# A change to a kernel

A Trainium2 kernel in Tile. Each change is traced through the code before it is run; then its result is given, and at the end why.

## The inputs

The reference program's inputs, by name, type and shape:

~~~text
x: float32 [2, 64, 64, 128]
L0_conv_w_qkv: float32 [128, 384]
L0_conv_pos_emb_h: float32 [127, 32]
L0_conv_pos_emb_w: float32 [127, 32]
L1_conv_norm_a: float32 [128]
L1_conv_norm_b: float32 [128]
L1_conv_Wl: float32 [128, 128]
L1_conv_bl: float32 [128]
L1_conv_Wr: float32 [128, 128]
L1_conv_br: float32 [128]
L1_conv_Wlg: float32 [128, 128]
L1_conv_blg: float32 [128]
L1_conv_Wrg: float32 [128, 128]
L1_conv_brg: float32 [128]
L1_conv_Wog: float32 [128, 128]
L1_conv_bog: float32 [128]
L1_conv_on_a: float32 [128]
L1_conv_on_b: float32 [128]
L1_conv_Wo: float32 [128, 128]
L1_conv_bo: float32 [128]
L2_attn_Wq: float32 [128, 128]
L2_attn_bq: float32 [128]
L2_attn_Wk: float32 [128, 128]
L2_attn_bk: float32 [128]
L2_attn_Wv: float32 [128, 128]
L2_attn_bv: float32 [128]
L2_attn_Wu: float32 [128, 256]
L2_attn_bu: float32 [256]
L2_attn_pos_w: float32 [4095]
L2_attn_ln_gamma: float32 [256]
L2_attn_ln_beta: float32 [256]
L2_attn_Wf: float32 [256, 128]
L2_attn_bf: float32 [128]
L2_ffn_gate_w: float32 [64, 128]
L2_ffn_gate_b: float32 [64]
L2_ffn_weight1: float32 [64, 129, 512]
L2_ffn_weight2: float32 [64, 513, 128]
L3_attn_Wq: float32 [128, 128]
L3_attn_bq: float32 [128]
L3_attn_Wk: float32 [128, 128]
L3_attn_bk: float32 [128]
L3_attn_Wv: float32 [128, 128]
L3_attn_bv: float32 [128]
L3_ffn_router_w: float32 [128, 8]
L3_ffn_router_b: float32 [8]
L3_ffn_expert_w: float32 [8, 128, 128]
L3_ffn_expert_b: float32 [8, 128]
~~~

## The kernel

This version passes the check below. Parts that the changes do not touch are left out, as marked.

~~~python
from contextlib import ExitStack
import concourse.bass as bass
import concourse.tile as tile
from concourse import mybir
from concourse.masks import make_identity, make_upper_triangular
from concourse._compat import with_exitstack
F32 = mybir.dt.float32
AF = mybir.ActivationFunctionType
ALU = mybir.AluOpType
AX = mybir.AxisListType
PSUM = bass.MemoryType.PSUM
P = 128
B = 2
S = 64
L = S * S
NC = L // P
C = 128
NH = 4
HD = C // NH
GROUP = 4
E1 = 64
FF = 512
E2 = 8
def row_bcast(v: bass.AP, n: int) -> bass.AP:
    return bass.AP(tensor=v.tensor, offset=v.offset, ap=[[0, P], [1, n]])
def column(v: bass.AP) -> bass.AP:
    return v.rearrange("(p o) -> p o", o=1)
class Net:
    def __init__(self, ctx, tc, ins, out):
        self.tc, self.nc = tc, tc.nc
        self.ins, self.out = ins, out
        nc = self.nc
        self.const = ctx.enter_context(tc.tile_pool(name="const", bufs=1))
        self.small = ctx.enter_context(tc.tile_pool(name="small", bufs=4))
        self.x = self.const.tile([P, B * NC, C], F32, tag="x", name="x")
        src = ins["x"].rearrange("b h w c -> (b h w) c").rearrange("(g p) c -> p g c", p=P)
        for g in range(0, B * NC, 8):
            nc.sync.dma_start(out=self.x[:, g : g + 8, :], in_=src[:, g : g + 8, :])
        self.ident = self.const.tile([P, P], F32, tag="ident", name="ident")
        make_identity(nc, self.ident)
        g4 = self.small.tile([P, C // GROUP], F32, tag="g4", name="g4")
        nc.vector.tensor_reduce(
            g4, self.ident.rearrange("p (g k) -> p g k", k=GROUP), AX.X, ALU.add
        )
        self.gmat = self.const.tile([P, C], F32, tag="gmat", name="gmat")
        nc.vector.tensor_scalar(
            self.gmat.rearrange("p (g k) -> p g k", k=GROUP),
            g4.unsqueeze(2).broadcast_to([P, C // GROUP, GROUP]),
            1.0 / GROUP,
            None,
            ALU.mult,
        )
    def load(self, pool, name, shape, src):
        t = pool.tile(shape, F32, tag=name, name=name)
        self.nc.sync.dma_start(out=t, in_=src)
        return t
    def load_T(self, pool, ps, name, src, rows, cols):
        nc = self.nc
        raw = self.small.tile([P, P], F32, tag="rawT", name=f"{name}_raw")
        nc.sync.dma_start(out=raw[:rows, :cols], in_=src)
        pt = ps.tile([P, 512], F32, tag="misc", name=f"{name}_ps")
        nc.tensor.transpose(pt[:cols, :rows], raw[:rows, :cols], self.ident[:rows, :rows])
        t = pool.tile([cols, rows], F32, tag=name, name=name)
        nc.scalar.copy(t, pt[:cols, :rows])
        return t
    def rstd(self, out, var, eps, n):
        nc = self.nc
        v = self.small.tile([P, n], F32, tag=f"rs_v{n}", name="rs_v")
        nc.vector.tensor_scalar(v, var, eps, None, ALU.add)
        s = self.small.tile([P, n], F32, tag=f"rs_s{n}", name="rs_s")
        nc.scalar.activation(s, v, AF.Sqrt)
        r = self.small.tile([P, n], F32, tag=f"rs_r{n}", name="rs_r")
        nc.vector.reciprocal(r, s)
        q = self.small.tile([P, n], F32, tag=f"rs_q{n}", name="rs_q")
        nc.vector.tensor_tensor(q, r, r, ALU.mult)
        nc.vector.tensor_tensor(q, q, v, ALU.mult)
        nc.vector.tensor_scalar(q, q, -0.5, 1.5, ALU.mult, ALU.add)
        nc.vector.tensor_tensor(out, r, q, ALU.mult)
    def group_stats(self, ps, b, xT=None):
        nc = self.nc
        st = self.small.tile([P, NC // 4, 6], F32, tag="gst", name=f"gst{b}")
        for g in range(NC // 4):
            pt = ps.tile([P, 512], F32, tag="misc", name=f"gt{b}_{g}")
            for i in range(4):
                nc.tensor.transpose(
                    pt[:, i * P : (i + 1) * P], self.x[:, b * NC + 4 * g + i, :], self.ident
                )
            nc.vector.bn_stats(st[:, g, :], pt)
            if xT is not None:
                nc.scalar.copy(xT[:, g * 512 : (g + 1) * 512], pt)
        mv = self.small.tile([P, 2], F32, tag="gmv", name=f"gmv{b}")
        nc.vector.bn_aggr(mv, st)
        pm = ps.tile([P, 512], F32, tag="misc", name=f"gpm{b}")
        nc.tensor.matmul(pm[:, 0:1], lhsT=self.gmat, rhs=mv[:, 0:1], start=True, stop=True)
        gm = self.small.tile([P, 1], F32, tag="gm", name=f"gm{b}")
        nc.vector.tensor_copy(gm, pm[:, 0:1])
        d = self.small.tile([P, 1], F32, tag="gd", name=f"gd{b}")
        nc.vector.tensor_tensor(d, mv[:, 0:1], gm, ALU.subtract)
        v = self.small.tile([P, 1], F32, tag="gv", name=f"gv{b}")
        nc.vector.scalar_tensor_tensor(v, d, d, mv[:, 1:2], ALU.mult, ALU.add)
        pv = ps.tile([P, 512], F32, tag="misc", name=f"gpv{b}")
        nc.tensor.matmul(pv[:, 0:1], lhsT=self.gmat, rhs=v, start=True, stop=True)
        gr = self.small.tile([P, 1], F32, tag="gr", name=f"gr{b}")
        self.rstd(gr, pv[:, 0:1], 1e-5, 1)
        return gm, gr
    def ln_stats(self, src, n, eps, tag):
        nc = self.nc
        mv = self.small.tile([P, n, 2], F32, tag=f"lmv{n}", name=f"mv_{tag}")
        for i in range(n):
            st = self.small.tile([P, 6], F32, tag="lst", name=f"st_{tag}{i}")
            nc.vector.bn_stats(st, src[:, i, :])
            nc.vector.bn_aggr(mv[:, i, :], st)
        r = self.small.tile([P, n], F32, tag=f"lr{n}", name=f"r_{tag}")
        self.rstd(r, mv[:, :, 1], eps, n)
        return mv, r
    def normalize(self, out, src, mv, r, i):
        self.nc.vector.tensor_scalar(
            out, src, mv[:, i, 0:1], r[:, i : i + 1], ALU.subtract, ALU.mult
        )
    def ln_T(self, pool, ps, b, xnT, tag, add_back=False):
        nc = self.nc
        mv, r = self.ln_stats(self.x[:, b * NC : (b + 1) * NC, :], NC, 1e-5, f"{tag}{b}")
        for g in range(NC // 4):
            pt = ps.tile([P, 512], F32, tag="misc", name=f"{tag}t{b}_{g}")
            xn = pool.tile([P, 4, C], F32, tag="xn", name=f"{tag}xn{b}_{g}", bufs=2)
# ... lines 126 to 133 left out
    def softmax_rows(self, ap, ps, tag, operands, scale):
        nc = self.nc
        sx = ap.tile([P, L], F32, tag="sx", name=f"sx{tag}", bufs=2)
        mx = self.small.tile([P, 8], F32, tag="mx", name=f"mx{tag}")
        for kb in range(8):
            sc = ps.tile([P, 512], F32, tag="sc", name=f"sc{tag}_{kb}", bufs=3)
# ... lines 140 to 150 left out
        neg = self.small.tile([P, 1], F32, tag="neg", name=f"neg{tag}")
        nc.vector.tensor_reduce(neg, mx, AX.X, ALU.max, negate=True)
        rs = self.small.tile([P, 2], F32, tag="rs", name=f"rs{tag}")
        for h in range(2):
            half = sx[:, h * (L // 2) : (h + 1) * (L // 2)]
            nc.scalar.activation(half, half, AF.Exp, bias=neg, accum_out=rs[:, h : h + 1])
        ri = self.small.tile([P, 1], F32, tag="ri", name=f"ri{tag}", bufs=8)
        nc.vector.tensor_tensor(ri, rs[:, 0:1], rs[:, 1:2], ALU.add)
        nc.vector.reciprocal(ri, ri)
        return sx, ri
    def transposed_probs(self, ap, ps, tag, sx, kb):
        nc = self.nc
        pt = ps.tile([P, 4, P], F32, tag="pt", name=f"pt{tag}_{kb}", bufs=2)
        for i in range(4):
            k0 = kb * 512 + i * P
            nc.tensor.transpose(pt[:, i, :], sx[:, k0 : k0 + P], self.ident)
        pr = ap.tile([P, 4, P], F32, tag="pr", name=f"pr{tag}_{kb}", bufs=3)
        if kb % 2:
            nc.vector.tensor_copy(pr, pt)
        else:
            nc.scalar.copy(pr, pt)
        return pr
    def layer0(self):
        nc, tc, ins = self.nc, self.tc, self.ins
        with ExitStack() as st:
            wp = st.enter_context(tc.tile_pool(name="l0w", bufs=1))
            ap = st.enter_context(tc.tile_pool(name="l0a", bufs=1))
            ps = st.enter_context(tc.tile_pool(name="l0p", bufs=2, space=PSUM))
            w = self.load(wp, "wqkv", [P, 3 * C], ins["L0_conv_w_qkv"])
            phT = self.load_T(wp, ps, "phT", ins["L0_conv_pos_emb_h"], 2 * S - 1, HD)
            pwT = self.load_T(wp, ps, "pwT", ins["L0_conv_pos_emb_w"], 2 * S - 1, HD)
            ka = ap.tile([P, L], F32, tag="ka", name="ka")
            for lo in (0, 32):
                nc.vector.tensor_copy(
                    ka[32:64, lo * S : (lo + 32) * S].rearrange("p (x y) -> p x y", y=S),
                    self.ident[32:64, 32:64].unsqueeze(2).broadcast_to([32, 32, S]),
                )
            nc.vector.tensor_copy(
                ka[64:128, :].rearrange("p (x y) -> p x y", y=S),
                self.ident[64:128, 64:128].unsqueeze(1).broadcast_to([S, S, S]),
            )
            for b in range(B):
                xT = ap.tile([P, L], F32, tag="xT", name=f"l0xT{b}", bufs=2)
                gm, gr = self.group_stats(ps, b, xT)
                nc.vector.tensor_scalar(xT, xT, gm, gr, ALU.subtract, ALU.mult)
                v = ap.tile([P, NC, C], F32, tag="v", name=f"l0v{b}", bufs=2)
                for g in range(NC // 4):
                    pv = ps.tile([P, 4, C], F32, tag="misc", name=f"l0pv{b}_{g}")
                    for i in range(4):
                        nc.tensor.matmul(
                            pv[:, i, :],
                            lhsT=xT[:, (4 * g + i) * P : (4 * g + i + 1) * P],
                            rhs=w[:, 2 * C :],
                            start=True,
                            stop=True,
                        )
                    nc.scalar.copy(v[:, 4 * g : 4 * g + 4, :], pv)
                for h in range(NH):
                    self.l0_head(ap, ps, b, h, xT, w, phT, pwT, ka, v)
    def l0_head(self, ap, ps, b, h, xT, w, phT, pwT, ka, v):
        nc = self.nc
        t = f"l0_{b}_{h}"
        hs = slice(h * HD, (h + 1) * HD)
        qa = ap.tile([P, 2, L], F32, tag="qa", name=f"qa{t}")
        for blk in range(8):
            cols = slice(blk * 512, (blk + 1) * 512)
            pq = ps.tile([P, 512], F32, tag="misc", name=f"pq{t}_{blk}")
            nc.tensor.matmul(pq[:HD], lhsT=w[:, hs], rhs=xT[:, cols], start=True, stop=True)
            nc.scalar.copy(qa[:HD, 0, cols], pq[:HD])
            nc.vector.tensor_copy(qa[:HD, 1, cols], pq[:HD])
            pk = ps.tile([P, 512], F32, tag="misc", name=f"pk{t}_{blk}")
            nc.tensor.matmul(
                pk[:HD],
                lhsT=w[:, C + h * HD : C + (h + 1) * HD],
                rhs=xT[:, cols],
                start=True,
                stop=True,
            )
            nc.scalar.activation(ka[:HD, cols], pk[:HD], AF.Copy, scale=float(HD) ** -0.5)
        for g in range(8):
            pw = ps.tile([P, 8, S], F32, tag="misc", name=f"pw{t}_{g}")
# ... lines 232 to 243 left out
            ph = ps.tile([P, 8, S], F32, tag="misc", name=f"ph{t}_{g}")
# ... lines 245 to 256 left out
        for q4 in range(NC // 4):
            oT = ps.tile([P, 4, P], F32, tag="oT", name=f"oT{t}_{q4}", bufs=1)
# ... lines 259 to 282 left out
            os = ap.tile([HD, 4, P], F32, tag="os", name=f"os{t}_{q4}", bufs=2)
            nc.scalar.copy(os, oT[:HD])
            po = ps.tile([P, 4, HD], F32, tag="misc", name=f"po{t}_{q4}")
# ... lines 286 to 292 left out
    def layer1(self):
        nc, tc, ins = self.nc, self.tc, self.ins
        with ExitStack() as st:
            wp = st.enter_context(tc.tile_pool(name="l1w", bufs=1))
            ps = st.enter_context(tc.tile_pool(name="l1p", bufs=3, space=PSUM))
            big = st.enter_context(tc.tile_pool(name="l1b", bufs=1))
            names = ("l", "r", "lg", "rg", "og")
            wcat = wp.tile([P, 5 * C], F32, tag="wcat", name="wcat")
            bcat = wp.tile([P, 5 * C], F32, tag="bcat", name="bcat")
# ... lines 302 to 312 left out
            xnT = big.tile([P, B * L], F32, tag="a", name="l1xnT")
            with tc.tile_pool(name="l1y", bufs=2) as yp:
                for b in range(B):
                    gm, gr = self.group_stats(ps, b)
                    pb = ps.tile([P, 512], F32, tag="misc", name=f"l1pb{b}")
# ... lines 318 to 325 left out
                    gb = yp.tile([P, 2, C], F32, tag="gb", name=f"l1gb{b}")
                    nc.vector.tensor_copy(gb.rearrange("p i c -> p (i c)"), pb[:, : 2 * C])
                    for g in range(4):
                        ch = b * NC + 8 * g
                        y = yp.tile([P, 8, C], F32, tag="y", name=f"l1y{b}_{g}")
# ... lines 331 to 340 left out
                        for half in range(2):
                            pt = ps.tile([P, 512], F32, tag="misc", name=f"l1pt{b}_{g}_{half}")
# ... lines 343 to 352 left out
            lr = big.tile([P, 2, C, S], F32, tag="lr", name="lr")
            gate = big.tile([P, S, C], F32, tag="gate", name="gate")
            with tc.tile_pool(name="l1t", bufs=3) as tp:
                for j in range(S):
                    rows = xnT[:, j::S]
                    p1 = ps.tile([P, 512], F32, tag="misc", name=f"l1p1_{j}")
                    nc.tensor.matmul(p1, lhsT=rows, rhs=wcat[:, :512], start=True, stop=True)
                    p2 = ps.tile([P, C], F32, tag="og", name=f"l1p2_{j}")
                    nc.tensor.matmul(p2, lhsT=rows, rhs=wcat[:, 512:], start=True, stop=True)
                    t = tp.tile([P, 5 * C], F32, tag="t", name=f"l1t{j}")
# ... lines 363 to 372 left out
            tri = big.tile([P, S, C], F32, tag="a", name="tri")
            for d8 in range(C // 8):
                pt = ps.tile([P, 8, S], F32, tag="misc", name=f"l1tri{d8}")
# ... lines 376 to 392 left out
            yT = big.tile([P, B * S, S], F32, tag="lr", name="l1yT")
            for g in range(S // 8):
# ... lines 395 to 406 left out
                for half in range(2):
                    j0 = 8 * g + 4 * half
                    pt = ps.tile([P, 4, P], F32, tag="misc", name=f"l1yt{g}_{half}")
# ... lines 410 to 415 left out
            for g in range(B * NC // 4):
                pt = ps.tile([P, 4, C], F32, tag="misc", name=f"l1o{g}")
# ... lines 418 to 431 left out
    def layer2_attn(self):
        nc, tc, ins = self.nc, self.tc, self.ins
        pos_w = ins["L2_attn_pos_rev"]
        with ExitStack() as st:
            wp = st.enter_context(tc.tile_pool(name="l2w", bufs=1))
            ap = st.enter_context(tc.tile_pool(name="l2a", bufs=1))
            ps = st.enter_context(tc.tile_pool(name="l2p", bufs=2, space=PSUM))
            flip = wp.tile([P, P], F32, tag="flip", name="flip")
# ... lines 440 to 449 left out
            toe = wp.tile([P, L], F32, tag="toe", name="toe")
            with tc.tile_pool(name="l2r", bufs=1) as rp:
                rev = rp.tile([P, L], F32, tag="rev", name="rev")
# ... lines 453 to 456 left out
                for g in range(L // 512):
                    cols = slice(g * 512, (g + 1) * 512)
                    pf = ps.tile([P, 512], F32, tag="misc", name=f"l2flip{g}")
                    nc.tensor.matmul(pf, lhsT=flip, rhs=rev[:, cols], start=True, stop=True)
                    nc.scalar.copy(toe[:, cols], pf)
            late = wp.tile([P, P], F32, tag="late", name="late")
            nc.vector.tensor_copy(late, toe[:, 0:1].broadcast_to([P, P]))
            tri = wp.tile([P, P], F32, tag="tri", name="tri")
# ... lines 465 to 479 left out
            for b in range(B):
                xnT = ap.tile([P, L], F32, tag="xnT", name=f"l2xnT{b}")
                self.ln_T(ap, ps, b, xnT, "l2", add_back=True)
                qT = ap.tile([P, L], F32, tag="qT", name=f"l2qT{b}")
                kT = ap.tile([P, L], F32, tag="kT", name=f"l2kT{b}")
                v = ap.tile([P, NC, C], F32, tag="v", name=f"l2v{b}")
                for g in range(L // 512):
                    cols = slice(g * 512, (g + 1) * 512)
                    for dst, wt, bt in ((qT, wq, bq), (kT, wk, bk)):
                        pq = ps.tile([P, 512], F32, tag="misc", name=f"l2pq{b}_{g}")
                        nc.tensor.matmul(pq, lhsT=wt, rhs=xnT[:, cols], start=True, stop=True)
                        nc.scalar.activation(dst[:, cols], pq, AF.Silu, bias=bt)
                    pv = ps.tile([P, 4, C], F32, tag="misc", name=f"l2pv{b}_{g}")
                    for i in range(4):
                        n = 4 * g + i
                        nc.tensor.matmul(
                            pv[:, i, :],
                            lhsT=xnT[:, n * P : (n + 1) * P],
                            rhs=wv,
# ... lines 499 to 502 left out
                    nc.vector.tensor_tensor(
                        vs, pv, bv.unsqueeze(1).broadcast_to([P, 4, C]), ALU.add
                    )
                    nc.scalar.activation(vs, vs, AF.Silu)
                suf = ap.tile([P, C], F32, tag="suf", name=f"suf{b}")
                nc.vector.memset(suf, 0.0)
                for qb in range(L // 512 - 1, -1, -1):
                    selfT = self.l2_scores(ap, ps, b, qb, qT, kT, v, tri)
                    pos = self.l2_positions(ps, b, qb, v, toe, late, suf)
                    self.l2_output(ap, ps, b, qb, selfT, pos, xnT, wu, bu, lg, lb, wf, bf)
    def l2_scores(self, ap, ps, b, qb, qT, kT, v, tri):
        nc = self.nc
        nk = 4 * qb + 4
        q0 = qb * 512
        av = ps.tile([P, 512], F32, tag="av", name=f"l2av{b}_{qb}", bufs=1)
        root = float(HD) ** -0.5
        def scores(k):
            off = max(0, k - 4 * qb) * P
            out = []
            for pair in range(2):
                t = f"{b}_{qb}_{k}_{pair}"
                sc = ps.tile([P, 2, 512], F32, tag="sc", name=f"l2sc{t}")
                for i in range(2):
                    h = 2 * pair + i
                    hs = slice(h * HD, (h + 1) * HD)
                    nc.tensor.matmul(
                        sc[:, i, off:],
                        lhsT=kT[hs, k * P : (k + 1) * P],
                        rhs=qT[hs, q0 + off : q0 + 512],
                        start=True,
                        stop=True,
                    )
                es = ap.tile([P, 2, 512], F32, tag="es", name=f"l2es{t}", bufs=6)
                part = es[:, :, off:]
                nc.scalar.activation(part, sc[:, :, off:], AF.Square, scale=root)
                nc.scalar.activation(part, part, AF.Silu)
                if k >= 4 * qb:
                    diag = es[:, :, off : off + P]
                    nc.vector.tensor_tensor(
                        diag, diag, tri.unsqueeze(1).broadcast_to([P, 2, P]), ALU.mult
                    )
                out.append(es)
            return k, off, out
        def values(k, off, out):
            for h in range(NH):
                hs = slice(h * HD, (h + 1) * HD)
                nc.tensor.matmul(
                    av[hs, off:],
                    lhsT=v[:, k, hs],
                    rhs=out[h // 2][:, h % 2, off:],
                    start=(k == 0),
                    stop=(k == nk - 1),
                )
        ahead = scores(0)
        for k in range(1, nk):
            now, ahead = ahead, scores(k)
            values(*now)
        values(*ahead)
        selfT = ap.tile([P, 512], F32, tag="selfT", name=f"l2sT{b}_{qb}", bufs=2)
        nc.vector.tensor_copy(selfT, av)
        return selfT
    def l2_positions(self, ps, b, qb, v, toe, late, suf):
        nc = self.nc
        pos = ps.tile([P, 4, C], F32, tag="pos", name=f"l2pos{b}_{qb}", bufs=1)
        for i in range(3, -1, -1):
            n = 4 * qb + i
            last = n == NC - 1
            for k in range(n + 1):
# ... lines 571 to 577 left out
            if not last:
                nc.tensor.matmul(pos[:, i, :], lhsT=late, rhs=suf, start=False, stop=True)
            nc.vector.tensor_tensor(suf, suf, v[:, n, :], ALU.add)
        return pos
    def l2_output(self, ap, ps, b, qb, selfT, pos, xnT, wu, bu, lg, lb, wf, bf):
        nc = self.nc
        t = f"{b}_{qb}"
        a = ap.tile([P, 4, 2 * C], F32, tag="cat", name=f"l2a{t}", bufs=2)
        nc.vector.tensor_copy(a[:, :, C:], pos)
        pt = ps.tile([P, 4, C], F32, tag="misc", name=f"l2st{t}")
# ... lines 588 to 595 left out
        u = ap.tile([P, 4, 2 * C], F32, tag="u", name=f"l2u{t}")
        for half in range(2):
            pu = ps.tile([P, 2, 2 * C], F32, tag="misc", name=f"l2pu{t}_{half}")
# ... lines 599 to 614 left out
        aT = ap.tile([P, 2, 512], F32, tag="aT", name=f"l2aT{t}")
        for k in range(2):
            pa = ps.tile([P, 4, P], F32, tag="misc", name=f"l2pa{t}_{k}")
# ... lines 618 to 620 left out
        po = ps.tile([P, 4, C], F32, tag="misc", name=f"l2po{t}")
# ... lines 622 to 630 left out
        o = ap.tile([P, 4, C], F32, tag="o", name=f"l2o{t}")
        nc.vector.tensor_tensor(o, po, bf.unsqueeze(1).broadcast_to([P, 4, C]), ALU.add)
        n0 = b * NC + 4 * qb
        xs = self.x[:, n0 : n0 + 4, :].rearrange("p i c -> p (i c)")
# ... lines 635 to 637 left out
    def layer2_ffn(self):
        nc, tc, ins = self.nc, self.tc, self.ins
        EG = 4
        with ExitStack() as st:
            wp = st.enter_context(tc.tile_pool(name="f2w", bufs=1))
            ap = st.enter_context(tc.tile_pool(name="f2a", bufs=1))
            ps = st.enter_context(tc.tile_pool(name="f2p", bufs=3, space=PSUM))
            ws = st.enter_context(tc.tile_pool(name="f2s", bufs=4))
            gwT = self.load_T(wp, ps, "gwT", ins["L2_ffn_gate_w"], E1, C)
            gb = wp.tile([P, 1], F32, tag="gb", name="f2gb")
            b2 = wp.tile([P, C], F32, tag="b2", name="f2b2")
# ... lines 649 to 652 left out
            b1 = wp.tile([E1, FF], F32, tag="b1", name="f2b1")
            nc.sync.dma_start(out=b1, in_=ins["L2_ffn_weight1"][:, C, :])
            b1T = wp.tile([P, FF // P, E1], F32, tag="b1T", name="f2b1T")
            for c in range(FF // P):
                pt = ps.tile([P, 512], F32, tag="misc", name=f"f2b1_{c}")
# ... lines 658 to 661 left out
            xn = ap.tile([P, B * NC, C], F32, tag="xn_all", name="f2xn")
            pr = ap.tile([P, L], F32, tag="pr", name="f2pr")
            for b in range(B):
                rows = slice(b * E1, (b + 1) * E1)
                mv, r = self.ln_stats(self.x[:, b * NC : (b + 1) * NC, :], NC, 1e-5, f"f2{b}")
                for g in range(NC // 4):
                    pt = ps.tile([P, 512], F32, tag="misc", name=f"f2t{b}_{g}")
# ... lines 669 to 675 left out
                    xT = ap.tile([P, 512], F32, tag="xT", name=f"f2xT{b}_{g}", bufs=2)
                    nc.scalar.copy(xT, pt)
                    pl = ps.tile([P, 512], F32, tag="misc", name=f"f2l{b}_{g}")
# ... lines 679 to 682 left out
            neg = self.small.tile([P, 1], F32, tag="neg", name="f2neg")
            nc.vector.tensor_reduce(neg, pr, AX.X, ALU.max, negate=True)
            sm = self.small.tile([P, 1], F32, tag="f2sm", name="f2sm")
# ... lines 686 to 688 left out
            m8 = self.small.tile([P, 8], F32, tag="m8", name="f2m8")
            nc.vector.max(m8, pr)
            rest = ap.tile([P, L], F32, tag="rest", name="f2rest")
            nc.vector.match_replace(out=rest, in_to_replace=m8, in_values=pr, imm_value=0.0)
            nc.vector.tensor_tensor(pr, pr, rest, ALU.subtract)
            prT = ap.tile([P, NC, P], F32, tag="rest", name="f2prT")
            for g in range(NC // 4):
                pt = ps.tile([P, 4, P], F32, tag="misc", name=f"f2prT{g}")
# ... lines 697 to 700 left out
            pool = wp.tile([P, B, E1], F32, tag="pool", name="f2pool")
            for b in range(B):
                pp = ps.tile([P, 512], F32, tag="misc", name=f"f2pp{b}")
# ... lines 704 to 712 left out
            NF = FF // P
            ph = ps.tile([P, E1, NF, B], F32, tag="ph", name="f2ph", bufs=1)
            w1 = ins["L2_ffn_weight1"]
            for g in range(E1 // EG):
                wt = ws.tile([P, EG, FF], F32, tag="w1", name=f"f2w1_{g}")
# ... lines 718 to 729 left out
            hid = wp.tile([P, E1, NF, B], F32, tag="hid", name="f2hid")
# ... lines 731 to 737 left out
            po = ps.tile([P, B, E1], F32, tag="po", name="f2po", bufs=1)
            w2 = ins["L2_ffn_weight2"]
            for g in range(E1 // EG):
                wt = ws.tile([P, EG, NF, C], F32, tag="w2", name=f"f2w2_{g}")
# ... lines 742 to 755 left out
            oT = wp.tile([P, P], F32, tag="oT", name="f2oT")
            nc.scalar.copy(oT, po.rearrange("p b e -> p (b e)"))
            pt = ps.tile([P, 512], F32, tag="misc", name="f2ot")
            nc.tensor.transpose(pt[:, :P], oT, self.ident)
            eo = wp.tile([P, C], F32, tag="eo", name="f2eo")
            nc.vector.tensor_tensor(eo, pt[:, :C], b2, ALU.add)
            for b in range(B):
                rows = slice(b * E1, (b + 1) * E1)
                for g in range(NC // 4):
                    pt = ps.tile([P, 4, C], F32, tag="misc", name=f"f2y{b}_{g}")
# ... lines 766 to 776 left out
    def layer3_attn(self):
        nc, tc, ins = self.nc, self.tc, self.ins
        with ExitStack() as st:
            wp = st.enter_context(tc.tile_pool(name="l3w", bufs=1))
            ap = st.enter_context(tc.tile_pool(name="l3a", bufs=1))
            ps = st.enter_context(tc.tile_pool(name="l3p", bufs=2, space=PSUM))
# ... lines 783 to 788 left out
            for b in range(B):
                xnT = ap.tile([P, L], F32, tag="xnT", name=f"l3xnT{b}")
                self.ln_T(ap, ps, b, xnT, "l3")
                qT = ap.tile([P, L], F32, tag="qT", name=f"l3qT{b}")
                kT = ap.tile([P, L], F32, tag="kT", name=f"l3kT{b}")
                v = ap.tile([P, NC, C], F32, tag="v", name=f"l3v{b}")
                for g in range(L // 512):
                    cols = slice(g * 512, (g + 1) * 512)
                    for dst, wt, bt in ((qT, wqT, bq), (kT, wkT, bk)):
                        pq = ps.tile([P, 512], F32, tag="misc", name=f"l3pq{b}_{g}")
                        nc.tensor.matmul(pq, lhsT=wt, rhs=xnT[:, cols], start=True, stop=True)
                        nc.scalar.activation(dst[:, cols], pq, AF.Identity, bias=bt)
                    pv = ps.tile([P, 4, C], F32, tag="misc", name=f"l3pv{b}_{g}")
# ... lines 802 to 816 left out
                for q in range(NC):
# ... lines 818 to 828 left out
                    o = ps.tile([P, C], F32, tag="oT", name=f"o{t}", bufs=1)
# ... lines 830 to 841 left out
    def layer3_ffn(self):
        nc, tc, ins = self.nc, self.tc, self.ins
        G = B * NC
        with ExitStack() as st:
            wp = st.enter_context(tc.tile_pool(name="f3w", bufs=1))
            ap = st.enter_context(tc.tile_pool(name="f3a", bufs=1))
            ps = st.enter_context(tc.tile_pool(name="f3p", bufs=2, space=PSUM))
# ... lines 849 to 853 left out
            eb = wp.tile([P, 4, C], F32, tag="eb", name="f3eb")
# ... lines 855 to 859 left out
            xnT = ap.tile([P, B, L], F32, tag="xnT", name="f3xnT")
            lg = ap.tile([P, G, E2], F32, tag="lg", name="f3lg")
            pl = ps.tile([P, G, E2], F32, tag="lg", name="f3pl", bufs=1)
# ... lines 863 to 873 left out
            mx = ap.tile([P, G], F32, tag="mx", name="f3mx")
# ... lines 875 to 878 left out
            pe = ap.tile([P, G, E2 + 6], F32, tag="pe", name="f3pe")
            nc.vector.memset(pe, -1.0)
            nc.scalar.activation(pe[:, :, :E2], lg, AF.Exp)
            top = ap.tile([P, G, 8], F32, tag="top", name="f3top")
# ... lines 883 to 885 left out
            rest = ap.tile([P, G, E2 + 6], F32, tag="rest", name="f3rest")
# ... lines 887 to 893 left out
            ri = ap.tile([P, G], F32, tag="ri", name="f3ri")
            nc.vector.tensor_tensor(ri, top[:, :, 0], top[:, :, 1], ALU.add)
            nc.vector.reciprocal(ri, ri)
            wt = ap.tile([P, G, 32], F32, tag="wt", name="f3wt")
# ... lines 898 to 903 left out
            for g4 in range(G // 4):
                pt = ps.tile([P, 512], F32, tag="misc", name=f"f3wT{g4}")
# ... lines 906 to 910 left out
                wT = ap.tile([P, P], F32, tag="wT", name=f"f3wTs{g4}", bufs=2)
                nc.scalar.copy(wT, pt[:, :P])
                pb = ps.tile([P, 4, C], F32, tag="misc", name=f"f3pb{g4}")
# ... lines 914 to 916 left out
                for i in range(4):
                    n = 4 * g4 + i
                    b, k = divmod(n, NC)
                    pe2 = ps.tile([P, E2, C], F32, tag="ex", name=f"f3ex{n}")
# ... lines 921 to 939 left out
STAGES = ("layer0", "layer1", "layer2_attn", "layer2_ffn", "layer3_attn", "layer3_ffn")
@with_exitstack
def kernel_body(ctx: ExitStack, tc: tile.TileContext, ins: dict, out: bass.AP):
    net = Net(ctx, tc, ins, out)
    for stage in STAGES:
        getattr(net, stage)()
_OUT = (B, S, S, C)
def kernel(**inputs):
# ... lines 948 to 954 left out
    at = _np.minimum(L - 1 + P - 1 - _np.arange(L + P - 1), len(pos) - 1)
# ... lines 956 to 958 left out
    for name, a in given.items():
        arrays[f"in_{name}_dram"] = a
        args[name] = nc.dram_tensor(
            f"in_{name}_dram", a.shape, _mybir.dt.from_np(a.dtype), kind="ExternalInput"
        ).ap()
    out = nc.dram_tensor("out_0_dram", _OUT, F32, kind="ExternalOutput").ap()
# ... lines 965 to 969 left out
~~~

## The check

Each version is built for the chip and then run in the instruction-level simulator with its race detector on. The run must end, and the outputs must be finite and agree with the reference within bounds. A version can fail by a data race, a semaphore race, a deadlock, NaN or inf, wrong values, a read of memory that it has not written, or a refusal by the build. The simulator fills memory that was never written with NaN and refuses most reads of bytes that still belong to an earlier tile. Tile gives a tile its slot at its first write; tiles of one tag take their slots in the order in which the code first writes them, while other ready work may be reordered; a deadlock over slots is found when the kernel is built. The race detector takes semaphore waits and drains, with what follows from them, as order. Queue order serves between TensorE's matmuls and transposes, except in the row-tile case below; on another engine it does not order a compute instruction's write after an earlier compute instruction's read, whatever the distance. It also counts as data races, when nothing orders them, two engines on one PSUM bank and 32-partition quadrant, reads included; two matmuls from different row tiles of one tiling mode into one bank and quadrant; and two Pool instructions in which different Q7 cores both read or both write the same 16 partitions, the cores being counted from each operand's start partition. A wait on an engine's compute instruction covers its earlier compute instructions. Most reads of SBUF or PSUM bytes last written under another tensor's name are refused, padding included.

## Change 1, to the kernel above

~~~diff
--- before.py
+++ after.py
@@ -38,7 +38,7 @@
             nc.sync.dma_start(out=self.x[:, g : g + 8, :], in_=src[:, g : g + 8, :])
         self.ident = self.const.tile([P, P], F32, tag="ident", name="ident")
         make_identity(nc, self.ident)
-        g4 = self.small.tile([P, C // GROUP], F32, tag="g4", name="g4")
+        g4 = self.small.tile([P, C // GROUP], F32, tag="g4", name="g4", bufs=1)
         nc.vector.tensor_reduce(
             g4, self.ident.rearrange("p (g k) -> p g k", k=GROUP), AX.X, ALU.add
         )
@@ -56,7 +56,7 @@
         return t
     def load_T(self, pool, ps, name, src, rows, cols):
         nc = self.nc
-        raw = self.small.tile([P, P], F32, tag="rawT", name=f"{name}_raw")
+        raw = self.small.tile([P, P], F32, tag="rawT", name=f"{name}_raw", bufs=2)
         nc.sync.dma_start(out=raw[:rows, :cols], in_=src)
         pt = ps.tile([P, 512], F32, tag="misc", name=f"{name}_ps")
         nc.tensor.transpose(pt[:cols, :rows], raw[:rows, :cols], self.ident[:rows, :rows])
@@ -170,15 +170,299 @@
         else:
             nc.scalar.copy(pr, pt)
         return pr
+    def tops(self, ps, tag, parts):
+        nc = self.nc
+        m = len(parts)
+        mx = self.small.tile([P, m], F32, tag="bmx", name=f"bmx_{tag}")
+        for i, part in enumerate(parts):
+            nc.vector.tensor_reduce(mx[:, i : i + 1], part, AX.X, ALU.max)
+        pt = ps.tile([P, 512], F32, tag="misc", name=f"bpt_{tag}")
+        for i in range(m):
+            nc.tensor.matmul(
+                pt[:1, i * P : (i + 1) * P],
+                lhsT=mx[:, i : i + 1],
+                rhs=self.ident,
+                start=True,
+                stop=True,
+            )
+        top = self.small.tile([1, m], F32, tag="btop", name=f"btop_{tag}")
+        nc.vector.tensor_reduce(
+            top, pt[:1, : m * P].rearrange("o (i p) -> o i p", p=P), AX.X, ALU.max
+        )
+        return top
+    def at_most(self, tag, total, limit):
+        nc = self.nc
+        ok = self.small.tile([1, 1], mybir.dt.int32, tag="bok", name=f"bok_{tag}")
+        nc.vector.tensor_scalar(ok, total, limit, None, ALU.is_le)
+        return nc.values_load(
+            ok[0:1, 0:1],
+            min_val=0,
+            max_val=1,
+            skip_runtime_bounds_check_because="it is a comparison's result",
+        )
     def layer0(self):
         nc, tc, ins = self.nc, self.tc, self.ins
         with ExitStack() as st:
             wp = st.enter_context(tc.tile_pool(name="l0w", bufs=1))
+            w = self.load(wp, "wqkv", [P, 3 * C], ins["L0_conv_w_qkv"])
+            pe = wp.tile([P, 2, 2 * S - 1], F32, tag="pe", name="l0pe")
+            xT = wp.tile([P, B, L], F32, tag="xT", name="l0xT")
+            with (
+                tc.tile_pool(name="l0s", bufs=2) as ap,
+                tc.tile_pool(name="l0sp", bufs=5, space=PSUM) as ps,
+            ):
+                raw = ap.tile([P, 2, HD], F32, tag="raw", name="l0raw")
+                nc.vector.memset(raw, 0.0)
+                for i, n in enumerate("hw"):
+                    nc.sync.dma_start(out=raw[: 2 * S - 1, i, :], in_=ins[f"L0_conv_pos_emb_{n}"])
+                    pt = ps.tile([P, 512], F32, tag="misc", name=f"l0pe{n}")
+                    nc.tensor.transpose(pt[:HD, :P], raw[:, i, :], self.ident)
+                    for lo in (0, 64):
+                        nc.scalar.copy(pe[lo : lo + HD, i, :], pt[:HD, : 2 * S - 1])
+                posq = ap.tile([P, 2, HD], F32, tag="posq", name="l0posq")
+                nc.vector.tensor_tensor(posq, raw, raw, ALU.mult)
+                posn = ap.tile([P, 2], F32, tag="posn", name="l0posn")
+                nc.vector.tensor_reduce(posn, posq, AX.X, ALU.add)
+                head = ap.tile([P, NH], F32, tag="head", name="l0head")
+                nc.vector.tensor_reduce(
+                    head, self.ident.rearrange("p (h d) -> p h d", d=HD), AX.X, ALU.add
+                )
+                norms = ps.tile([P, 2, B * NC, NH], F32, tag="norms", name="l0norms", bufs=1)
+                for b in range(B):
+                    gm, gr = self.group_stats(ps, b, xT[:, b, :])
+                    nc.vector.tensor_scalar(
+                        xT[:, b, :], xT[:, b, :], gm, gr, ALU.subtract, ALU.mult
+                    )
+                    for g in range(NC // 4):
+                        cols = slice(g * 512, (g + 1) * 512)
+                        for j in range(2):
+                            pq = ps.tile([P, 512], F32, tag="misc", name=f"l0n{b}_{g}_{j}")
+                            nc.tensor.matmul(
+                                pq,
+                                lhsT=w[:, j * C : (j + 1) * C],
+                                rhs=xT[:, b, cols],
+                                start=True,
+                                stop=True,
+                            )
+                            sq = ap.tile([P, 512], F32, tag="sq", name=f"l0sq{b}_{g}_{j}")
+                            nc.scalar.activation(sq, pq, AF.Square)
+                            for i in range(4):
+                                nc.tensor.matmul(
+                                    norms[:, j, b * NC + 4 * g + i, :],
+                                    lhsT=sq[:, i * P : (i + 1) * P],
+                                    rhs=head,
+                                    start=True,
+                                    stop=True,
+                                )
+                top = self.tops(
+                    ps,
+                    "l0",
+                    [
+                        norms[:, 0, :, :].rearrange("p n h -> p (n h)"),
+                        norms[:, 1, :, :].rearrange("p n h -> p (n h)"),
+                        posn[:, 0:1],
+                        posn[:, 1:2],
+                    ],
+                )
+                s1 = self.small.tile([1, 1], F32, tag="bs1", name="l0s1")
+                nc.vector.tensor_tensor(s1, top[:, 2:3], top[:, 3:4], ALU.add)
+                nc.vector.tensor_scalar(s1, s1, 4.0, None, ALU.mult)
+                s2 = self.small.tile([1, 1], F32, tag="bs2", name="l0s2")
+                nc.vector.tensor_scalar(s2, top[:, 1:2], 2.0 / HD, None, ALU.mult)
+                nc.vector.tensor_tensor(s1, s1, s2, ALU.add)
+                nc.vector.tensor_tensor(s1, s1, top[:, 0:1], ALU.mult)
+                small = self.at_most("l0", s1, 60.0**2)
+            with tc.If(small > 0) as fits:
+                self.l0_bounded(xT, w, pe)
+            with fits.Else():
+                self.l0_any(xT, w, pe)
+    def l0_values(self, ps, b, xT, w, v, ones=False):
+        nc = self.nc
+        for g in range(NC // 4):
+            pv = ps.tile([P, 4, C], F32, tag="misc", name=f"l0pv{b}_{g}_{ones}")
+            for i in range(4):
+                nc.tensor.matmul(
+                    pv[:, i, :],
+                    lhsT=xT[:, b, (4 * g + i) * P : (4 * g + i + 1) * P],
+                    rhs=w[:, 2 * C :],
+                    start=True,
+                    stop=True,
+                )
+            nc.scalar.copy(
+                v[:, 4 * g : 4 * g + 4, :, :HD],
+                pv.rearrange("p i (h d) -> p i h d", d=HD),
+            )
+    def l0_bounded(self, xT, w, pe):
+        nc, tc = self.nc, self.tc
+        H2 = L // 2
+        with (
+            tc.tile_pool(name="l0bw", bufs=1) as wp,
+            tc.tile_pool(name="l0b", bufs=2) as ap,
+            tc.tile_pool(name="l0bp", bufs=2, space=PSUM) as ps,
+        ):
+            wqk = wp.tile([P, 2, 2, 2, 64], F32, tag="wqk", name="wqk")
+            nc.vector.memset(wqk, 0.0)
+            nc.vector.tensor_copy(
+                wqk[:, :, :, :, :HD].rearrange("p j a h d -> p (j a h) d"),
+                w[:, : 2 * C].rearrange("p (g d) -> p g d", d=HD),
+            )
+            kas = []
+            for i in range(2):
+                ka = wp.tile([P, L], F32, tag=f"ka{i}", name=f"ka{i}")
+                for lo in (32, 96):
+                    for half in range(2):
+                        nc.vector.tensor_copy(
+                            ka[lo : lo + 32, half * H2 : (half + 1) * H2].rearrange(
+                                "p (x y) -> p x y", y=S
+                            ),
+                            self.ident[lo : lo + 32, lo : lo + 32]
+                            .unsqueeze(2)
+                            .broadcast_to([32, 32, S]),
+                        )
+                kas.append(ka)
+            v1 = wp.tile([P, NC, NH, HD + 1], F32, tag="v1", name="l0v1")
+            nc.vector.memset(v1[:, :, :, HD:], 1.0)
+            os = wp.tile([P, 512], F32, tag="os", name="l0os")
+            nc.vector.memset(os, 0.0)
+            for b in range(B):
+                self.l0_values(ps, b, xT, w, v1)
+                for pair in range(2):
+                    ka = kas[pair]
+                    for g in range(L // 512):
+                        cols = slice(g * 512, (g + 1) * 512)
+                        pk = ps.tile([P, 512], F32, tag="misc", name=f"l0pk{b}_{pair}_{g}")
+                        nc.tensor.matmul(
+                            pk,
+                            lhsT=wqk[:, 1, pair, :, :].rearrange("p h d -> p (h d)"),
+                            rhs=xT[:, b, cols],
+                            start=True,
+                            stop=True,
+                        )
+                        root = float(HD) ** -0.5
+                        nc.scalar.activation(ka[:HD, cols], pk[:HD], AF.Copy, scale=root)
+                        nc.vector.tensor_scalar(
+                            ka[64 : 64 + HD, cols], pk[64 : 64 + HD], root, None, ALU.mult
+                        )
+                    for half in range(2):
+                        qa, ew = self.l0_queries(ap, ps, b, pair, half, xT, wqk, pe)
+                        for qb in range(4):
+                            self.l0_block(ap, ps, b, pair, half, qb, qa, ew, ka, v1, os)
+    def l0_queries(self, ap, ps, b, pair, half, xT, wqk, pe):
+        nc = self.nc
+        t = f"{b}_{pair}_{half}"
+        H2 = L // 2
+        qa = ap.tile([P, 2, H2], F32, tag="qa", name=f"l0qa{t}")
+        ew = ap.tile([P, 2, H2], F32, tag="ew", name=f"l0ew{t}")
+        for g in range(H2 // 512):
+            cols = slice(g * 512, (g + 1) * 512)
+            pq = ps.tile([P, 512], F32, tag="misc", name=f"l0pq{t}_{g}")
+            nc.tensor.matmul(
+                pq,
+                lhsT=wqk[:, 0, pair, :, :].rearrange("p h d -> p (h d)"),
+                rhs=xT[:, b, half * H2 + g * 512 : half * H2 + (g + 1) * 512],
+                start=True,
+                stop=True,
+            )
+            nc.scalar.copy(qa[:, 0, cols], pq)
+            nc.vector.tensor_copy(qa[:, 1, cols], pq)
+        for g in range(4):
+            ph = ps.tile([P, 8, S], F32, tag="misc", name=f"l0ph{t}_{g}")
+            for i in range(8):
+                row = 8 * g + i
+                at = S - 1 - (half * (S // 2) + row)
+                for lo in (0, 64):
+                    nc.tensor.matmul(
+                        ph[lo : lo + 64, i, :],
+                        lhsT=pe[lo : lo + HD, 0, at : at + S],
+                        rhs=qa[lo : lo + HD, 0, row * S : (row + 1) * S],
+                        start=True,
+                        stop=True,
+                    )
+            cols = slice(g * 512, (g + 1) * 512)
+            for lo in (0, 64):
+                for kh, copy in ((0, nc.scalar.copy), (1, nc.vector.tensor_copy)):
+                    copy(
+                        qa[lo + 32 : lo + 64, kh, cols].rearrange("p (x y) -> p x y", y=S),
+                        ph[lo + 32 * kh : lo + 32 * kh + 32],
+                    )
+        for g in range(4):
+            pw = ps.tile([P, 16, S // 2], F32, tag="misc", name=f"l0pw{t}_{g}")
+            for i in range(16):
+                y = 16 * g + i
+                for lo in (0, 64):
+                    nc.tensor.matmul(
+                        pw[lo : lo + 64, i, :],
+                        lhsT=pe[lo : lo + HD, 1, S - 1 - y : 2 * S - 1 - y],
+                        rhs=qa[lo : lo + HD, 0, y::S],
+                        start=True,
+                        stop=True,
+                    )
+            for h in range(2):
+                rows = slice(64 * h, 64 * h + 64)
+                dst = ew[rows, h, :].rearrange("p (x y) -> p y x", y=S)
+                nc.scalar.activation(dst[:, 16 * g : 16 * g + 16, :], pw[rows], AF.Exp)
+        nc.sync.dma_start(out=ew[64:128, 0, :], in_=ew[0:64, 0, :])
+        nc.sync.dma_start(out=ew[0:64, 1, :], in_=ew[64:128, 1, :])
+        return qa, ew
+    def l0_block(self, ap, ps, b, pair, half, qb, qa, ew, ka, v1, os):
+        nc = self.nc
+        t = f"{b}_{pair}_{half}_{qb}"
+        qs = slice(qb * 512, (qb + 1) * 512)
+        o = ps.tile([P, 512], F32, tag="o", name=f"l0o{t}")
+        def scores(k):
+            sc = ps.tile([P, 2, 512], F32, tag="sc", name=f"l0sc{t}_{k}")
+            for h in range(2):
+                rows = slice(64 * h, 64 * h + 64)
+                nc.tensor.matmul(
+                    sc[:, h, :],
+                    lhsT=ka[rows, k * P : (k + 1) * P],
+                    rhs=qa[rows, k // (NC // 2), qs],
+                    start=True,
+                    stop=True,
+                )
+            es = ap.tile([P, 2, 512], F32, tag="es", name=f"l0es{t}_{k}", bufs=3)
+            nc.scalar.activation(es, sc, AF.Exp)
+            nc.vector.tensor_tensor(es, es, ew[:, :, qs], ALU.mult)
+            return k, es
+        def values(k, es):
+            for h in range(2):
+                nc.tensor.matmul(
+                    o[64 * h : 64 * h + HD + 1, :],
+                    lhsT=v1[:, k, 2 * pair + h, :],
+                    rhs=es[:, h, :],
+                    start=(k == 0),
+                    stop=(k == NC - 1),
+                )
+        waiting = [scores(0), scores(1)]
+        for k in range(2, NC):
+            waiting.append(scores(k))
+            values(*waiting.pop(0))
+        for one in waiting:
+            values(*one)
+        po = ps.tile([P, 4, 2, 64], F32, tag="misc", name=f"l0po{t}")
+        for h, copy in ((0, nc.scalar.copy), (1, nc.vector.tensor_copy)):
+            rows = slice(64 * h, 64 * h + HD + 1)
+            copy(os[rows], o[rows])
+        for i in range(4):
+            nc.tensor.transpose(
+                po[:, i, :, :].rearrange("p h d -> p (h d)"),
+                os[:, i * P : (i + 1) * P],
+                self.ident,
+            )
+        ri = self.small.tile([P, 4, 2], F32, tag="ri42", name=f"l0ri{t}")
+        nc.vector.reciprocal(ri, po[:, :, :, HD])
+        y = ap.tile([P, 4, 2, HD], F32, tag="y", name=f"l0y{t}", bufs=1)
+        nc.vector.tensor_tensor(
+            y, po[:, :, :, :HD], ri.unsqueeze(3).broadcast_to([P, 4, 2, HD]), ALU.mult
+        )
+        n0 = b * NC + half * (NC // 2) + 4 * qb
+        xs = self.x[:, n0 : n0 + 4, pair * 64 : pair * 64 + 64]
+        nc.gpsimd.tensor_tensor(xs, xs, y.rearrange("p i h d -> p i (h d)"), ALU.add)
+    def l0_any(self, xT, w, pe):
+        nc, tc = self.nc, self.tc
+        with ExitStack() as st:
             ap = st.enter_context(tc.tile_pool(name="l0a", bufs=1))
             ps = st.enter_context(tc.tile_pool(name="l0p", bufs=2, space=PSUM))
-            w = self.load(wp, "wqkv", [P, 3 * C], ins["L0_conv_w_qkv"])
-            phT = self.load_T(wp, ps, "phT", ins["L0_conv_pos_emb_h"], 2 * S - 1, HD)
-            pwT = self.load_T(wp, ps, "pwT", ins["L0_conv_pos_emb_w"], 2 * S - 1, HD)
             ka = ap.tile([P, L], F32, tag="ka", name="ka")
             for lo in (0, 32):
                 nc.vector.tensor_copy(
@@ -190,23 +474,13 @@
                 self.ident[64:128, 64:128].unsqueeze(1).broadcast_to([S, S, S]),
             )
             for b in range(B):
-                xT = ap.tile([P, L], F32, tag="xT", name=f"l0xT{b}", bufs=2)
-                gm, gr = self.group_stats(ps, b, xT)
-                nc.vector.tensor_scalar(xT, xT, gm, gr, ALU.subtract, ALU.mult)
-                v = ap.tile([P, NC, C], F32, tag="v", name=f"l0v{b}", bufs=2)
-                for g in range(NC // 4):
-                    pv = ps.tile([P, 4, C], F32, tag="misc", name=f"l0pv{b}_{g}")
-                    for i in range(4):
-                        nc.tensor.matmul(
-                            pv[:, i, :],
-                            lhsT=xT[:, (4 * g + i) * P : (4 * g + i + 1) * P],
-                            rhs=w[:, 2 * C :],
-                            start=True,
-                            stop=True,
-                        )
-                    nc.scalar.copy(v[:, 4 * g : 4 * g + 4, :], pv)
+                v = ap.tile([P, NC, NH, HD], F32, tag="v", name=f"l0v{b}")
+                self.l0_values(ps, b, xT, w, v)
+                v = v.rearrange("p n h d -> p n (h d)")
                 for h in range(NH):
-                    self.l0_head(ap, ps, b, h, xT, w, phT, pwT, ka, v)
+                    self.l0_head(
+                        ap, ps, b, h, xT[:, b, :], w, pe[:HD, 0, :], pe[:HD, 1, :], ka, v
+                    )
     def l0_head(self, ap, ps, b, h, xT, w, phT, pwT, ka, v):
         nc = self.nc
         t = f"l0_{b}_{h}"
@@ -516,46 +790,47 @@
         q0 = qb * 512
         av = ps.tile([P, 512], F32, tag="av", name=f"l2av{b}_{qb}", bufs=1)
         root = float(HD) ** -0.5
-        def scores(k):
-            off = max(0, k - 4 * qb) * P
-            out = []
-            for pair in range(2):
-                t = f"{b}_{qb}_{k}_{pair}"
-                sc = ps.tile([P, 2, 512], F32, tag="sc", name=f"l2sc{t}")
+        def scores(h, k2):
+            hs = slice(h * HD, (h + 1) * HD)
+            t = f"{b}_{qb}_{h}_{k2}"
+            sc = ps.tile([P, 2, 512], F32, tag="sc", name=f"l2sc{t}")
+            offs = [max(0, k2 + i - 4 * qb) * P for i in range(2)]
+            for i in range(2):
+                k0 = (k2 + i) * P
+                nc.tensor.matmul(
+                    sc[:, i, offs[i] :],
+                    lhsT=kT[hs, k0 : k0 + P],
+                    rhs=qT[hs, q0 + offs[i] : q0 + 512],
+                    start=True,
+                    stop=True,
+                )
+            es = ap.tile([P, 2, 512], F32, tag="es", name=f"l2es{t}", bufs=3)
+            if offs[1] == 0:
+                nc.scalar.activation(es, sc, AF.Square, scale=root)
+                nc.scalar.activation(es, es, AF.Silu)
+            else:
                 for i in range(2):
-                    h = 2 * pair + i
-                    hs = slice(h * HD, (h + 1) * HD)
-                    nc.tensor.matmul(
-                        sc[:, i, off:],
-                        lhsT=kT[hs, k * P : (k + 1) * P],
-                        rhs=qT[hs, q0 + off : q0 + 512],
-                        start=True,
-                        stop=True,
-                    )
-                es = ap.tile([P, 2, 512], F32, tag="es", name=f"l2es{t}", bufs=6)
-                part = es[:, :, off:]
-                nc.scalar.activation(part, sc[:, :, off:], AF.Square, scale=root)
-                nc.scalar.activation(part, part, AF.Silu)
-                if k >= 4 * qb:
-                    diag = es[:, :, off : off + P]
-                    nc.vector.tensor_tensor(
-                        diag, diag, tri.unsqueeze(1).broadcast_to([P, 2, P]), ALU.mult
-                    )
-                out.append(es)
-            return k, off, out
-        def values(k, off, out):
-            for h in range(NH):
-                hs = slice(h * HD, (h + 1) * HD)
+                    part = es[:, i, offs[i] :]
+                    nc.scalar.activation(part, sc[:, i, offs[i] :], AF.Square, scale=root)
+                    nc.scalar.activation(part, part, AF.Silu)
+                    if k2 + i >= 4 * qb:
+                        diag = es[:, i, offs[i] : offs[i] + P]
+                        nc.vector.tensor_tensor(diag, diag, tri, ALU.mult)
+            return h, k2, offs, es
+        def values(h, k2, offs, es):
+            hs = slice(h * HD, (h + 1) * HD)
+            for i in range(2):
                 nc.tensor.matmul(
-                    av[hs, off:],
-                    lhsT=v[:, k, hs],
-                    rhs=out[h // 2][:, h % 2, off:],
-                    start=(k == 0),
-                    stop=(k == nk - 1),
-                )
-        ahead = scores(0)
-        for k in range(1, nk):
-            now, ahead = ahead, scores(k)
+                    av[hs, offs[i] :],
+                    lhsT=v[:, k2 + i, hs],
+                    rhs=es[:, i, offs[i] :],
+                    start=(k2 + i == 0),
+                    stop=(k2 + i == nk - 1),
+                )
+        steps = [(h, k2) for h in range(NH) for k2 in range(0, nk, 2)]
+        ahead = scores(*steps[0])
+        for step in steps[1:]:
+            now, ahead = ahead, scores(*step)
             values(*now)
         values(*ahead)
         selfT = ap.tile([P, 512], F32, tag="selfT", name=f"l2sT{b}_{qb}", bufs=2)
~~~

### Trace

1. Hunks in diff order.
- `g4` gets `bufs=1`; `rawT` gets `bufs=2`.
- New `tops` and `at_most`: small tags `bmx`, `btop`, `bok`, one PSUM `misc` tile, a `values_load`.
- New `layer0`: `pe` [128,2,127], `xT` [128,2,4096], pools `l0s` and `l0sp` (`misc` 5 slots, `norms` 1), then `tc.If` and `Else`.
- `l0_values`, `l0_bounded`, `l0_queries`, `l0_block`: `wqk`, `ka0`, `ka1`, `v1`, `os`, `qa`, `ew`, `es`, `y`; PSUM tags `misc`, `o`, `sc`.
- `l0_any`: the old path, fed from `xT[:, b, :]` and `pe[:HD]`.
- `l2_scores`: steps over (h, k2), `es` with 3 slots, `av` accumulated head by head.

2. `g4` is one tile. `rawT` is written by a DMA and read by one transpose, so each slot frees before the third load needs it.

3. PSUM space. Pool `l0sp`: 5 `misc` banks plus `norms` at 2·64·4·4 = 2048 B, 6 banks. Pool `l0bp`: `misc` 2, `o` 2, `sc` 2 slots of 2 banks, 8 of 8 banks, with `l0sp` closed. Both fit.

4. SBUF per partition in the bounded branch, with E = bytes. `x` 32768, `ident` and `gmat` 1024, `w` 1536, `pe` 1016, `xT` 32768, `wqk` 2048, two `ka` 32768, `v1` 32·4·33·4 = 16896, `os` 2048, `qa` 2·16384, `ew` 2·16384, `es` 3·4096 = 12288, `y` 1024. The sum is 201720 B, 197 KiB. The Trainium skill, page "SBUF — State Buffer", gives about 208 KiB usable, which leaves about 11 KiB for pool `small`. Its printed tags are mostly 128 B or less per slot; some are in left-out lines, so the total cannot be formed. A refusal for space is possible but not shown.

5. Prologue reads. `raw` is zeroed whole and the DMA fills rows 0..126, so the transpose reads written bytes. `pe` is written on partitions 0..31 and 64..95 and read only there. All 512 columns of `norms` are written with `start=True, stop=True`: 2·8·2·4 matmuls of 4 columns. In `tops`, parts 0 and 1 each put one PSUM input on VectorE, and `pt[:1, :512]` is fully written for m = 4.

6. Which branch runs? `s1` = max‖q‖² · (4·(max‖ph‖² + max‖pw‖²) + max‖k‖²/16), compared with 3600. The inputs are not printed. With normalized `xT` and weights of ordinary scale, ‖q‖² over 32 channels has a maximum of some tens to a hundred, and the bracket is a few units when the position embeddings are small. The bounded branch is then the likely one, though this rests on the data.

7. First writes in `l0_bounded`. `ka` rows 32..63 and 96..127 come from `ident`, rows 0..31 and 64..95 from `pk`. `qa[:, 0]` and `qa[:, 1]` are copied whole from `pq`, whose padded rows are zero through `nc.vector.memset(wqk, 0.0)`. `ew[0:64, 0]` and `ew[64:128, 1]` are written for y = 0..63 over g = 0..3, and the two DMAs fill the other halves. `os` rows 33..63 and 97..127 hold the memset zeros. No unwritten read appears.

8. Indices. `at` runs from 63 (half 0, row 0) to 0 (half 1, row 31), so `at + S` ≤ 127, the width of `pe`. For `pw`, y = 0 gives 63:127 and y = 63 gives 0:64. `qa[..., y::S]` has 2048/64 = 32 columns, matching `S // 2`. Key block k = 16 selects `qa[rows, 1]`, and `ka` repeats its one-hot after 32 key rows, which agrees.

9. Do the `ph` matmuls put two row tiles on one bank and quadrant? `ph` is [128,8,64] fp32, 2048 B, one bank. For each i, `lo = 0` contracts over partitions 0..31 and writes `ph[0:64, i, :]`, quadrants 0 and 1. `lo = 64` contracts over partitions 64..95 and writes `ph[64:128, i, :]`, quadrants 2 and 3. The row tiles differ, the quadrants are disjoint. `pw` has the same layout. Inside one tile the check's condition is not met, although the two row tiles do share a bank with only queue order between them.

10. Across tiles of `misc`. With 2 slots, `ph` g = 2 reuses the bank of g = 0 after that tile's release, which follows the ScalarE and VectorE copies that waited on its matmuls. That chain is semaphore order. The copies out of `ph` (quadrants 0 and 2 on ScalarE, 1 and 3 on VectorE) touch different quadrants.

11. `l0_block`. `sc[:, 0, :]` from row tile 0..63 lands in the first bank and `sc[:, 1, :]` from row tile 64..127 in the second. `o[0:33]` covers quadrants 0 and 1, `o[64:97]` quadrants 2 and 3, both with a full 128-row contraction. The Trainium skill, page "PSUM — Partial Sum Buffer", states that a `first_mm` clears only the quadrants it writes, so the two groups in `o` stay independent. Slots of `es`: scores 0, 1, 2 take three, `values(0)` precedes `scores(3)` on TensorE, and `sc` frees after the Exp. No cycle forms. The GpSimd add reads `xs` and `y` from partition 0 over 128 partitions, one core per 16.

12. Values. exp(q·k·root + height term) times exp(width term) is normalized by the ones column at `po[:, :, :, HD]`. The bound limits the total to 60, and exp(60)·4096 is finite in fp32. Agreement with the old formulas rests on `l0_head` lines that are left out.

13. `l2_scores`. Both `sc` matmuls now use one row tile and separate banks. `av[hs]` is quadrant h, started at k = 0 with offset 0. Take qb = 1: k2 = 0 and 2 give offs [0,0] and need no mask; k2 = 4 gives [0,128] and masks blocks 4 and 5; k2 = 6 gives [256,384]. For qb = 0, k2 = 0 gives [0,128] and masks both. `offs[1] == 0` implies k2+1 ≤ 4qb, and since k2+1 is odd, it lies below 4qb, so the diagonal never falls in the unmasked arm. `values` reads only `es[:, i, offs[i]:]`, which was written.

14. The `Else` path reads `pe[:HD]` and a `v` written whole by `l0_values`. `group_stats` for both b now runs before any add into `self.x`, and each b reads its own rows.

15. Weighing. No fault follows from the printed lines. The open points are the `small` pool total, the branch taken, and the left-out `l0_head` formulas. The riskiest new access is the pair of row tiles writing one bank in `ph` and `pw`; it is closed by `ph[lo : lo + 64, i, :]` and `pw[lo : lo + 64, i, :]`, which keep each row tile on its own quadrants. The version is forecast to pass.

Verdict before the run: it passes the check (chance of passing: 66 in 100).

### Result

The version passed the check. It also gave the right result on a Trainium2 chip.

## Why change 1 passed

A near version failed with a data race:

~~~text
PsumBankConflict: PSUM bank conflict (core 0): PE WRITE(l0po0_0_0_0_1168) and the earlier PE WRITE(l0po0_0_0_0_1168) both use PSUM bank 0, partitions 0-31, and nothing orders them: the earlier instruction is PE instruction #604 and engine PE is only synchronized with PE instructions through #599. PSUM collision: two Tensor Engine matmuls from different row tiles (stationary operands at SBUF partitions 0 and 64, tiling mode 64x128) write the same PSUM bank quadrant (partitions 0-127 and 0-127) without ordering. The PE array runs different row tiles of one tiling mode concurrently; on trn2 this is NRT error 1004 (PSUM_COLLISION) at 4 or more fp32 columns per matmul and silently wrong sums at 1 [cut]
~~~

From that version to this one:

~~~diff
--- before.py
+++ after.py
@@ -323,4 +323,6 @@
             v1 = wp.tile([P, NC, NH, HD + 1], F32, tag="v1", name="l0v1")
             nc.vector.memset(v1[:, :, :, HD:], 1.0)
+            os = wp.tile([P, 512], F32, tag="os", name="l0os")
+            nc.vector.memset(os, 0.0)
             for b in range(B):
                 self.l0_values(ps, b, xT, w, v1)
@@ -345,5 +347,5 @@
                         qa, ew = self.l0_queries(ap, ps, b, pair, half, xT, wqk, pe)
                         for qb in range(4):
-                            self.l0_block(ap, ps, b, pair, half, qb, qa, ew, ka, v1)
+                            self.l0_block(ap, ps, b, pair, half, qb, qa, ew, ka, v1, os)
     def l0_queries(self, ap, ps, b, pair, half, xT, wqk, pe):
         nc = self.nc
@@ -403,5 +405,5 @@
         nc.sync.dma_start(out=ew[0:64, 1, :], in_=ew[64:128, 1, :])
         return qa, ew
-    def l0_block(self, ap, ps, b, pair, half, qb, qa, ew, ka, v1):
+    def l0_block(self, ap, ps, b, pair, half, qb, qa, ew, ka, v1, os):
         nc = self.nc
         t = f"{b}_{pair}_{half}_{qb}"
@@ -438,13 +440,14 @@
         for one in waiting:
             values(*one)
-        os = ap.tile([P, 512], F32, tag="os", name=f"l0os{t}", bufs=1)
-        po = ps.tile([P, 4, 2, HD + 1], F32, tag="misc", name=f"l0po{t}")
+        po = ps.tile([P, 4, 2, 64], F32, tag="misc", name=f"l0po{t}")
         for h, copy in ((0, nc.scalar.copy), (1, nc.vector.tensor_copy)):
             rows = slice(64 * h, 64 * h + HD + 1)
             copy(os[rows], o[rows])
-            for i in range(4):
-                nc.tensor.transpose(
-                    po[:, i, h, :], os[rows, i * P : (i + 1) * P], self.ident[rows, rows]
-                )
+        for i in range(4):
+            nc.tensor.transpose(
+                po[:, i, :, :].rearrange("p h d -> p (h d)"),
+                os[:, i * P : (i + 1) * P],
+                self.ident,
+            )
         ri = self.small.tile([P, 4, 2], F32, tag="ri42", name=f"l0ri{t}")
         nc.vector.reciprocal(ri, po[:, :, :, HD])
~~~

The easiest place to break is in `l0_block`, where two heads' outputs are transposed into the one-bank tile `po` (4·2·64·4 = 2048 B). The near version wrote `po[:, i, h, :]` from `os[rows, ...]` with `self.ident[rows, rows]`, so operands started at partition 0 for h = 0 and at 64 for h = 1, and each transpose wrote all 128 partitions. The message names this: two PE writes to `l0po0_0_0_0_1168`, stationary operands at partitions 0 and 64, tiling mode 64x128, #604 unordered. The rule is in the message; the Trainium skill, page "PSUM — Partial Sum Buffer", agrees that different row tiles may not access one bank at once.

The passing lines transpose `os[:, i * P : (i + 1) * P]` against the whole `self.ident`: one row tile, so queue order holds. That reads all 128 partitions, while the copies fill only rows 0..32 and 64..96. `nc.vector.memset(os, 0.0)` on the single `wp` tile writes the rest once.

`ph` and `pw` still put two row tiles on one bank, on disjoint quadrants. The vendor sentence quoted on that page bars this per bank, wider than the message's bank and quadrant; the chip run gave the right result.

The trace in hindsight. Steps 9 and 11 applied the row-tile rule correctly to `ph`, `pw`, `sc` and `o`, and step 7 found the memset behind `os` rows 33..63 and 97..127. The trace never tested the transposes into `po` for row tiles, which is where the near version broke; step 15 ranked `ph` and `pw` riskiest instead. Step 6 guessed the branch from unprinted inputs; the near version's conflict on a tile named `l0po` makes the bounded branch likely. Steps 4 and 12 rested on left-out lines. The pass settles that SBUF space sufficed and that the values agree on the branch taken; nothing printed shows the other branch run.

To carry over. When a change packs several heads on different partition ranges, check every TensorE write into a shared PSUM tile, transposes included: operands starting at partitions 0 and 64 are different row tiles and, in one tiling mode, must not share a bank and quadrant unordered. If one full-height transpose replaces them, check who wrote the gap rows it now reads.
